# A change to a kernel

A Trainium2 kernel in raw Bass. Each change is traced through the code before it is run; then its result is given, and at the end why.

## The inputs

From the reference program:

~~~python
kernel_name = 'mk_adaln_attn_ffn_d1_seqx_r4_9a31cd'
~~~

The reference program's inputs, by name, type and shape:

~~~text
x: float32 [4, 512, 256]
cond_256: float32 [4, 64]
L0_cond_q_right: float32 [4, 64]
L0_cond_spectral_gate: float32 [1, 1, 1, 64]
L0_attn_Wq: float32 [256, 256]
L0_attn_bq: float32 [256]
L0_attn_Wk: float32 [256, 256]
L0_attn_bk: float32 [256]
L0_attn_Wv: float32 [256, 256]
L0_attn_bv: float32 [256]
L0_cond2_Wq: float32 [256, 256]
L0_cond2_Wk: float32 [256, 256]
L0_cond2_Wv: float32 [256, 256]
L0_cond2_Wo: float32 [256, 256]
L0_cond2_g1w: float32 [256, 64]
L0_cond2_g1b: float32 [256]
L0_cond2_b1w: float32 [256, 64]
L0_cond2_b1b: float32 [256]
L0_cond2_g2w: float32 [256, 64]
L0_cond2_g2b: float32 [256]
L0_cond2_b2w: float32 [256, 64]
L0_cond2_b2b: float32 [256]
L0_cond2_gate_w: float32 [1024, 256]
L0_cond2_hid_w: float32 [1024, 256]
L0_cond2_out_w: float32 [256, 1024]
L0_ffn_weight_int8: int8 [256, 256]
L0_ffn_weight_scale: float32 [256, 1]
L0_ffn_bias: float32 [256]
~~~

## The kernel

This version passes the check below. Parts that the changes do not touch are left out, as marked.

~~~python
from contextlib import ExitStack
import numpy as np
import concourse.bass as bass
from concourse import mybir
ALU = mybir.AluOpType
ACT = mybir.ActivationFunctionType
AX = mybir.AxisListType
F32 = mybir.dt.float32
F32R = mybir.dt.float32r
BF16 = mybir.dt.bfloat16
I32 = mybir.dt.int32
I8 = mybir.dt.int8
P = 128
B, T, D = 4, 512, 256
C = D // P
NT = T // P
HEADS, DH = 16, 16
HG = 4
GROUPS = HEADS // HG
HID = 1024
NF = HID // P
QD = 64
DT = 64
EPS_Q, EPS_N, EPS_S = 1e-8, 1e-6, 1e-5
MASKED = -3e38
ROUND = 1.5 * 2.0 ** 23
RSQRT_SEED = 0x5F3759DF
PARTS = 3
Q_RUNS = [(0, 3), (0, 2), (0, 1)]
K_RUNS = [(0, 3), (1, 3), (2, 3)]
ROWS = DH * 6
SHIFT = 2
M_ORDER = []
for _u in range(HEADS * NT):
    M_ORDER.append(("max", _u))
    if _u % (HG * NT) == 1 and _u > HG * NT:
        M_ORDER.append(("turn", _u // (HG * NT) - 1))
M_ORDER.append(("turn", GROUPS - 1))
NM = len(M_ORDER)
M_TURN = [M_ORDER.index(("turn", g)) for g in range(GROUPS)]
M_AHEAD = 32
STEPS = GROUPS * NT * 2
Q_AFTER_F = 2
M_BEHIND = {4: (1, 1, 1, 1, 2, 1), 5: (1, 1, 1, 1, 2, 2), 6: (1, 1, 1, 1, 2, 2), 7: (1, 2, 1, 2, 2, 1)}
DOWN_LAG = 2
STK = 16 * 7
M_AHEAD_FIRST = 20
def m_schedule(first):
    at, plan = M_AHEAD_FIRST if first else M_AHEAD, []
    for t in range(STEPS):
        n = 3 if first and t < 8 else 2
        plan.append(list(range(at, min(at + n, NM))))
        at = min(at + n, NM)
    return plan
def rotation_tables():
    sl = np.array([[1, -1, -1, -1], [1, 1, -1, 1], [1, 1, 1, -1], [1, -1, 1, 1]], np.float32)
    sr = np.array([[1, -1, -1, -1], [1, 1, 1, -1], [1, -1, 1, 1], [1, 1, -1, 1]], np.float32)
    conj = np.array([1, -1, -1, -1], np.float32)
    sr = sr * np.array([[conj[k ^ j] for j in range(4)] for k in range(4)], np.float32)
    return sl, sr
def build(nc, xT, rot, cst, wa, ba, bv, wq2, wo, wg, wu, wd, gbw, gbb, condT, w8, ws8, onesr, out):
    with ExitStack() as ctx:
        def sb(name, shape, dt=F32, c=ctx):
            return c.enter_context(nc.sbuf_tensor(name, shape, dt))
        def sem(name):
            return ctx.enter_context(nc.semaphore(name))
        pairs = [ctx.enter_context(nc.psum_tensor(f"banks{2 * i}{2 * i + 1}", [P, 2, 512], F32)) for i in range(4)]
        bank = [pairs[i // 2][:, i % 2, :] for i in range(8)]
        w1h, w1l = sb("w1h", [P, C, 3 * D], F32R), sb("w1l", [P, C, 3 * D], F32R)
        mih, mil = sb("mih", [P, C, D], F32R), sb("mil", [P, C, D], F32R)
        w2h, w2l = sb("w2h", [P, C, 3 * D], F32R), sb("w2l", [P, C, 3 * D], F32R)
        woh, wol = sb("woh", [P, C, D], F32R), sb("wol", [P, C, D], F32R)
        wgh, wgl = sb("wgh", [P, C, HID], F32R), sb("wgl", [P, C, HID], F32R)
        wuh, wul = sb("wuh", [P, C, HID], F32R), sb("wul", [P, C, HID], F32R)
        wdh, wdl = sb("wdh", [P, NF, D], F32R), sb("wdl", [P, NF, D], F32R)
        w8b = sb("w8b", [P, C, D], BF16)
        ident = sb("ident", [P, P])
        mask = sb("mask", [P, P])
        onesc = sb("onesc", [P, 2])
        bv16 = sb("bv16", [P, D])
        bqk = sb("bqk", [P, 4])
        gball = sb("gball", [P, B, 8])
        gb1, gb2 = sb("gb1", [P, 4]), sb("gb2", [P, 4])
        sc8 = sb("sc8", [P, 4])
        small = sb("small", [P, 80])
        xf = sb("xf", [P, C, T])
        sqr = sb("sqr", [P, 2, T])
        xh, xl = sb("xh", [P, C, T], F32R), sb("xl", [P, C, T], F32R)
        x1b, x3b = sb("x1b", [P, C, T]), sb("x3b", [P, C, T])
        vx = sb("vx", [P, NT, HEADS, 2 * DH])
        onat, oraw = sb("onat", [P, NT, D]), sb("oraw", [P, 2, T])
        nm1, z1, rz1 = small[:, 0:4], small[:, 4:8], small[:, 8:12]
        nsum, nxs, nseed, nsq, nt_, nr = (small[:, 12 + 4 * i:16 + 4 * i] for i in range(6))
        amax, acur, gmax, xsc, xinv = (small[:, 36 + i:37 + i] for i in range(5))
        rzos = [small[:, 44:60], small[:, 60:76]]
        nmx = sb("nmx", [P, 2, HG * NT])
        nb = sb("nb", [HG * NT, 2, SHIFT, P], BF16)
        def scope(*tensors):
            with ExitStack() as c:
                got = [sb(*t, c=c) for t in tensors]
            return got
        h1h, h1l, h2h, h2l, sg, hf, swh, swl = scope(
            ("h1h", [P, C, T], F32R), ("h1l", [P, C, T], F32R), ("h2h", [P, C, T], F32R), ("h2l", [P, C, T], F32R),
            ("sg", [P, 2, T], F32), ("hf", [P, 2, T], F32), ("swh", [P, 3, T], F32R), ("swl", [P, 3, T], F32R))
        SL = T + 384 + 256 + 128
        _a, _b, _c, _d, pf, vt, ph, pl = scope(
            ("pad0", [P, C, T], F32), ("pad1", [P, C, T], F32), ("pad2", [P, C, T], F32), ("pad3", [P, C, T], F32),
            ("pf", [P, SL], F32), ("vt", [P, NT, D], F32), ("ph", [P, SL], F32R), ("pl", [P, SL], F32R))
        (p2,) = scope(("p2", [P, 4, HG, T], F32))
        st1, st2, sto, rott, cstt, gbwt, condt, gbbt, bvt, w8i, mt_, mi_ = scope(
            ("st1", [P, C, 3 * D], F32), ("st2", [P, C, 3 * D], F32), ("sto", [P, C, D], F32),
            ("rott", [P, 140], F32), ("cstt", [P, 136], F32), ("gbwt", [DT, 4, D], F32), ("condt", [DT, B], F32),
            ("gbbt", [P, 8], F32), ("bvt", [P, D], F32), ("w8i", [P, C, D // 4], I32), ("mt_", [P, C, D], F32),
            ("mi_", [P, C, D], F32))
        ctx.enter_context(nc.sbuf_tensor("region1", [P, 36 * 256], F32))
        qs, ks = scope(("qs", [ROWS + SHIFT, HEADS, T], BF16), ("ks", [ROWS + SHIFT, HEADS, T], BF16))
        q1h, q1l, v1h, v1l = scope(("q1h", [P, 4, T], F32R), ("q1l", [P, 4, T], F32R),
                                   ("v1h", [P, NT, D], F32R), ("v1l", [P, NT, D], F32R))
        xr1, xr3 = scope(("xr1", [P, B - 1, C, T], F32), ("xr3", [P, B - 1, C, T], F32))
        ctx.enter_context(nc.sbuf_tensor("region2", [P, 32 * 256], F32))
        (qp,) = scope(("qp", [P, 4, 3, T], BF16))
        oh, ol = scope(("oh", [P, C, T], F32R), ("ol", [P, C, T], F32R))
        q8, yt = scope(("q8", [P, 2, C, T], BF16), ("yt", [P, 4, T], F32))
        ctx.enter_context(nc.sbuf_tensor("region3", [P, 12 * 256], F32))
        x1d = nc.dram_tensor("x1d", [B, P, C, T], F32).ap()
        x3d = nc.dram_tensor("x3d", [B, P, C, T], F32).ap()
        qpd = nc.dram_tensor("qpd", [C, 2, PARTS, P, T], BF16).ap()
        rowd = nc.dram_tensor("rowd", [GROUPS, SHIFT, HG * T], BF16).ap()
        ld_rot, ld_cst, ld_w1, ld_misc, ld_w2, ld_wo, ld_w8 = (sem(f"ld_{n}") for n in ("rot", "cst", "w1", "misc", "w2", "wo", "w8"))
        ld_st = [sem("ld_stage0"), sem("ld_stage1")]
        su_dve, su_act, su_pe, su_pool = sem("su_dve"), sem("su_act"), sem("su_pe"), sem("su_pool")
        x_in, xh_ok, xl_ok = sem("x_in"), sem("xh_ok"), sem("xl_ok")
        x1_out, x3_out, y_out, re_in = sem("x1_out"), sem("x3_out"), sem("y_out"), [sem(f"re_in{i}") for i in range(3)]
        qkv1_ps, qk1h_ok, qk1l_ok, vt_ok, v1h_ok, v1l_ok = (sem(n) for n in ("qkv1_ps", "qk1h_ok", "qk1l_ok", "vt_ok", "v1h_ok", "v1l_ok"))
        lg_ps, masked_ok, nm1_ok, p1_ok, rz1_ok, ph_ok, pl_ok = (sem(n) for n in ("lg_ps", "masked_ok", "nm1_ok", "p1_ok", "rz1_ok", "ph_ok", "pl_ok"))
        x1_ps, x1_ok = sem("x1_ps"), sem("x1_ok")
        nrm = [dict((n, sem(f"{n}_{k}")) for n in ("sq_ok", "sqs_ok", "sum_ps", "chain", "bc_ps", "hf_ok", "hh_ok", "hl_ok", "gb_ok")) for k in (1, 2)]
        qkv2_ps, qa_ok, r_ok, qb_ok, qc_ok, vx_ok = (sem(n) for n in ("qkv2_ps", "qa_ok", "r_ok", "qb_ok", "qc_ok", "vx_ok"))
        qp_out, stk = [sem("qp_out0"), sem("qp_out1")], [sem(f"stk{g}") for g in range(GROUPS)]
        m_ps, m_ok, nb_ok = sem("m_ps"), sem("m_ok"), sem("nb_ok")
        row_out, row_in = sem("row_out"), [sem("row_in0"), sem("row_in1")]
        st_ps, exp_ok, pv_ps, oraw_ok, ot_ps, rzo_ok, on_ok = (sem(n) for n in ("st_ps", "exp_ok", "pv_ps", "oraw_ok", "ot_ps", "rzo_ok", "on_ok"))
        of_ps, oh_ok, ol_ok, wo_ps, x2_ok = (sem(n) for n in ("of_ps", "oh_ok", "ol_ok", "wo_ps", "x2_ok"))
        g_ps, u_ps, sg_ok, hf_ok, swh_ok, swl_ok, d_ps, x3_ok, am_ok = (sem(n) for n in ("g_ps", "u_ps", "sg_ok", "hf_ok", "swh_ok", "swl_ok", "d_ps", "x3_ok", "am_ok"))
        gmax_ok, xs_ok, ra_ok, rb_ok, q8_ok, y_ps, yt_ok, y_ok = (sem(n) for n in ("gmax_ok", "xs_ok", "ra_ok", "rb_ok", "q8_ok", "y_ps", "yt_ok", "y_ok"))
        block = ctx.enter_context(nc.Block())
        def jcols(j):
            at = sum(T - P * i for i in range(j))
            return at, at + T - P * j
        @block.sync
        def _(sp):
            sp.dma_start(rott[:, :], rot).then_inc(ld_rot, 16)
            sp.dma_start(cstt[:, :], cst[:, 0:136]).then_inc(ld_rot, 16)
            sp.dma_start(st1[:, :, :], wa.rearrange("(k p) o -> p k o", p=P)).then_inc(ld_w1, 16)
            sp.dma_start(xf[:, :, :], xT[0].rearrange("(k p) t -> p k t", p=P)).then_inc(x_in, 16)
            for dst, src in ((ident[:, :], cst[:, 136:136 + P]), (mask[:, :], cst[:, 136 + P:136 + 2 * P]),
                             (onesc[:, :], cst[:, 136 + 2 * P:138 + 2 * P]), (bqk[:, :], ba), (bvt[:, :], bv),
                             (gbwt[:, :, :], gbw), (condt[:, :], condT), (gbbt[:, :], gbb), (sc8[:, :], ws8)):
                sp.dma_start(dst, src).then_inc(ld_misc, 16)
            sp.dma_start(st2[:, :, :], wq2.rearrange("(k p) o -> p k o", p=P)).then_inc(ld_w2, 16)
            sp.dma_start(sto[:, :, :], wo.rearrange("(k p) o -> p k o", p=P)).then_inc(ld_wo, 16)
            sp.dma_start(w8i[:, :, :], w8.rearrange("(k p) o -> p k o", p=P)).then_inc(ld_w8, 16)
            def row(n, g):
                sp.wait_ge(m_ok, n * NM + M_TURN[g] + 1)
                sp.dma_start(rowd[g].rearrange("s (r l) -> r s l", l=P), nb[:, g % 2, :, :]).then_inc(row_out, 16)
                sp.wait_ge(row_out, n * 16 * GROUPS + 16 * (g + 1))
                sp.dma_start(qs[ROWS:ROWS + SHIFT, HG * g:HG * (g + 1), :],
                             rowd[g].rearrange("s (h l) -> s h l", l=T)).then_inc(row_in[g % 2], 16)
            def body(old, new):
                if new is not None:
                    sp.wait_ge(x1_ok, new * 4 + 4)
                    sp.dma_start(x1d[new], x1b[:, :, :]).then_inc(x1_out, 16)
                    for ct in range(C):
                        sp.wait_ge(qc_ok, new * 4 + 2 * ct + 2)
                        sp.dma_start(qpd[ct].rearrange("o s p t -> p (o s) t"),
                                     qp[:, 2 * ct:2 * ct + 2, :, :].rearrange("p o s t -> p (o s) t")).then_inc(qp_out[ct], 16)
                        for g in (2 * ct, 2 * ct + 1):
                            sp.dma_start(ks[ROWS:ROWS + SHIFT, HG * g:HG * (g + 1), :], onesr).then_inc(stk[g], 16)
                        sp.wait_ge(qp_out[ct], new * 16 + 16)
                        for g in (2 * ct, 2 * ct + 1):
                            for op, stack, runs in ((0, qs, Q_RUNS), (1, ks, K_RUNS)):
                                at = 0
                                for a, b in runs:
                                    rows = qpd[ct, op, a:b].rearrange("s (d h) t -> (s d) h t", d=DH)
                                    sp.dma_start(stack[at:at + DH * (b - a), HG * g:HG * (g + 1), :],
                                                 rows[:, HG * (g % 2):HG * (g % 2 + 1), :]).then_inc(stk[g], 16)
                                    at += DH * (b - a)
                    row(new, 0)
                if old is not None and new is not None:
                    sp.wait_ge(x3_ok, old * 2 + 2)
                    sp.dma_start(x3d[old], x3b[:, :, :]).then_inc(x3_out, 16)
                if new is not None:
                    row(new, 1)
                    sp.wait_ge(nrm[0]["hh_ok"], new * 2 + 2)
                    sp.wait_ge(nrm[0]["hl_ok"], new * 2 + 2)
                    nxt = new + 1
                    sp.dma_start(xf[:, :, :], xT[nxt].rearrange("(k p) t -> p k t", p=P)).then_inc(x_in, 16)
                    row(new, 2)
                    row(new, 3)
            body(None, 0)
            with sp.Fori(0, B - 1) as i:
                body(i, i + 1)
            sp.wait_ge(pv_ps, B * STEPS)
            for b in range(B - 1):
                sp.dma_start(xr3[:, b, :, :], x3d[b]).then_inc(re_in[b], 16)
                sp.dma_start(xr1[:, b, :, :], x1d[b]).then_inc(re_in[b], 16)
            for k in range(B * C):
                b = (k // C + B - 1) % B
                sp.wait_ge(y_ok, k + 1)
                src = x1b[:, k % C, :] if b == B - 1 else xr1[:, b, k % C, :]
                sp.dma_start(out[b, P * (k % C):P * (k % C + 1), :], src).then_inc(y_out, 16)
            sp.wait_ge(y_out, 16 * B * C)
            sp.wait_ge(x1_out, 16 * B)
            sp.wait_ge(x3_out, 16 * (B - 1))
            sp.wait_ge(x_in, 16 * (B + 1))
        @block.tensor
        def _(pe):
            def mm(o, l, r, start, stop):
                return nc.tensor.matmul(o, l, r, start=start, stop=stop)
            def mm3(o, lh, ll, rh, rl, start, stop):
                mm(o, lh, rh, start, False)
                mm(o, lh, rl, False, False)
                return mm(o, ll, rh, False, stop)
            def norm_sum(k, n, bk):
                s = nrm[k]
                pe.wait_ge(s["sqs_ok"], n + 1)
                for tt in range(NT):
                    last = mm(bank[bk][:, tt:tt + 1], sqr[:, 0, P * tt:P * (tt + 1)], onesc[:, 0:1], True, True)
                last.then_inc(s["sum_ps"], 1)
            def norm_spread(k, n, bk):
                s = nrm[k]
                pe.wait_ge(s["chain"], n * CH + CH)
                for tt in range(NT):
                    last = mm(bank[bk][:, P * tt:P * (tt + 1)], nr[:, tt:tt + 1].broadcast_to([P, P]), ident[:, :], True, True)
                last.then_inc(s["bc_ps"], 1)
            def max_entry(n, p):
                bk = bank[4 + p % 2]
                if p >= 2:
                    pe.wait_ge(m_ok, n * NM + p - 1)
                else:
                    pe.wait_ge(vx_ok, n * 2 + p + 1)
                kind, u = M_ORDER[p]
                if kind == "max":
                    g, c, lt = u // (HG * NT), u % (HG * NT) // NT, u % NT
                    h = HG * g + c
                    if u % (HG * NT) == 0:
                        pe.wait_ge(stk[g], n * STK + STK)
                    mm(bk[:, :], qs[0:ROWS, h, P * lt:P * (lt + 1)], ks[0:ROWS, h, :], True, True).then_inc(m_ps, 1)
                else:
                    pe.wait_ge(m_ok, n * NM + M_ORDER.index(("max", (u + 1) * HG * NT - 1)) + 1)
                    nc.tensor.transpose(bk[0:HG * NT, 0:P], nmx[:, u % 2, :], ident[:, :]).then_inc(m_ps, 1)
            def pv(n, q):
                g, mt, pair = q // 8, q % 8 // 2, q % 2
                if q % 8 == 0 and g >= 2:
                    pe.wait_ge(on_ok, n * GROUPS + g - 1)
                for j in range(2):
                    c = 2 * pair + j
                    last = mm(bank[6 + g % 2][32 * c:32 * c + 32, :], vx[:, mt, HG * g + c, :], p2[:, q // 2 % 4, c, :],
                              mt == 0, mt == NT - 1)
                last.then_inc(pv_ps, 1)
            def turn_o(n, g):
                pe.wait_ge(oraw_ok, n * GROUPS + g + 1)
                for lt in range(NT):
                    last = nc.tensor.transpose(bank[6 + g % 2][:, P * lt:P * (lt + 1)], oraw[:, g % 2, P * lt:P * (lt + 1)], ident[:, :])
                last.then_inc(ot_ps, 1)
            pe.wait_ge(ld_misc, 16 * 9)
            for i in range(8):
                last = mm(bank[0][:, 4 * i:4 * i + 4], gbwt[:, i // 2, P * (i % 2):P * (i % 2 + 1)], condt[:, :], True, True)
            last.then_inc(su_pe, 1)
            pe.wait_ge(su_dve, SU_MT)
            pe.wait_ge(ld_w1, 16)
            for ct in range(C):
                for half, (c0, c1) in enumerate(((0, 2 * D), (2 * D, 3 * D))):
                    for kt in range(C):
                        last = mm(bank[1 + 2 * ct + half][:, 0:c1 - c0], mt_[:, kt, P * ct:P * (ct + 1)], st1[:, kt, c0:c1],
                                  kt == 0, kt == C - 1)
                    last.then_inc(su_pe, 1)
            def body(old, new):
                if new is not None:
                    pe.wait_ge(xh_ok, new + 1)
                    pe.wait_ge(xl_ok, new + 1)
                    if old is None:
                        pe.wait_ge(su_dve, SU_W1)
                for u in range(4):
                    if old is not None and u == 1:
                        pe.wait_ge(exp_ok, old * STEPS + STEPS)
                        pv(old, STEPS - 1)
                    if old is not None and u == 3:
                        turn_o(old, GROUPS - 1)
                    if new is not None:
                        for kt in range(C):
                            last = mm3(bank[u][:, :], w1h[:, kt, P * u:P * (u + 1)], w1l[:, kt, P * u:P * (u + 1)],
                                       xh[:, kt, :], xl[:, kt, :], kt == 0, kt == C - 1)
                        last.then_inc(qkv1_ps, 1)
                if old is not None:
                    pe.wait_ge(on_ok, old * GROUPS + GROUPS)
                    for ct in range(C):
                        for lt in range(NT):
                            last = nc.tensor.transpose(bank[6 + ct][:, P * lt:P * (lt + 1)], onat[:, lt, P * ct:P * (ct + 1)], ident[:, :])
                        last.then_inc(of_ps, 1)
                if new is not None:
                    for vv in range(2):
                        for j in range(2):
                            tt = 2 * vv + j
                            for kt in range(C):
                                last = mm3(bank[4 + vv][:, D * j:D * (j + 1)], xh[:, kt, P * tt:P * (tt + 1)], xl[:, kt, P * tt:P * (tt + 1)],
                                           w1h[:, kt, 2 * D:3 * D], w1l[:, kt, 2 * D:3 * D], kt == 0, kt == C - 1)
                        last.then_inc(qkv1_ps, 1)
                if old is not None:
                    pe.wait_ge(oh_ok, old * 2 + 2)
                    pe.wait_ge(ol_ok, old * 2 + 2)
                    for m in range(C):
                        for kt in range(C):
                            last = mm3(bank[6 + m][:, :], woh[:, kt, P * m:P * (m + 1)], wol[:, kt, P * m:P * (m + 1)],
                                       oh[:, kt, :], ol[:, kt, :], kt == 0, kt == C - 1)
                        last.then_inc(wo_ps, 1)
                if new is not None:
                    pe.wait_ge(qk1l_ok, new * 4 + 4)
                    for jt in range(NT):
                        for ct in range(C):
                            last = mm3(bank[jt][:, 0:T - P * jt], q1h[:, 2 + ct, P * jt:P * (jt + 1)], q1l[:, 2 + ct, P * jt:P * (jt + 1)],
                                       q1h[:, ct, P * jt:T], q1l[:, ct, P * jt:T], ct == 0, ct == C - 1)
                        last.then_inc(lg_ps, 1)
                if old is not None:
                    norm_sum(1, old, 6)
                if new is not None:
                    pe.wait_ge(vt_ok, new * 2 + 2)
                    for m in range(C):
                        for kt in range(C):
                            mm3(bank[4 + m][:, :], mih[:, kt, P * m:P * (m + 1)], mil[:, kt, P * m:P * (m + 1)],
                                xh[:, kt, :], xl[:, kt, :], kt == 0, False)
                    pe.wait_ge(v1h_ok, new * 2 + 2)
                    pe.wait_ge(v1l_ok, new * 2 + 2)
                    if old is not None:
                        norm_spread(1, old, 6)
                    for jt in range(NT):
                        pe.wait_ge(ph_ok, new * NT + jt + 1)
                        pe.wait_ge(pl_ok, new * NT + jt + 1)
                        a, b = jcols(jt)
                        for m in range(C):
                            last = mm3(bank[4 + m][:, P * jt:T], v1h[:, jt, P * m:P * (m + 1)], v1l[:, jt, P * m:P * (m + 1)],
                                       ph[:, a:b], pl[:, a:b], False, jt == NT - 1)
                            if jt == NT - 1:
                                last.then_inc(x1_ps, 1)
                elif old is not None:
                    norm_spread(1, old, 6)
                def down(f):
                    pe.wait_ge(swh_ok, old * NF + f + 1)
                    pe.wait_ge(swl_ok, old * NF + f + 1)
                    for m in range(C):
                        last = mm3(bank[6 + m][:, :], wdh[:, f, P * m:P * (m + 1)], wdl[:, f, P * m:P * (m + 1)],
                                   swh[:, f % 3, :], swl[:, f % 3, :], f == 0, f == NF - 1)
                    last.then_inc(d_ps, 1)
                if old is not None:
                    if new is None or not isinstance(old, int):
                        pe.wait_ge(su_pool, SU_POOL)
                ahead = iter(range(M_AHEAD if old is not None else M_AHEAD_FIRST))
                def m_behind(f, part):
                    if new is not None and f in M_BEHIND:
                        for p in [next(ahead, None) for _ in range(M_BEHIND[f][part])]:
                            if p is not None:
                                max_entry(new, p)
                def qk2(u):
                    op, ct = u % 2, u // 2
                    if u >= 2:
                        pe.wait_ge(r_ok, new * 4 + u - 1)
                    c0 = D * op + P * ct
                    for kt in range(C):
                        if u == 0:
                            pe.wait_ge(nrm[0]["hh_ok"], new * 2 + kt + 1)
                            pe.wait_ge(nrm[0]["hl_ok"], new * 2 + kt + 1)
                        last = mm3(bank[4 + u % 2][:, :], w2h[:, kt, c0:c0 + P], w2l[:, kt, c0:c0 + P],
                                   h1h[:, kt, :], h1l[:, kt, :], kt == 0, kt == C - 1)
                    last.then_inc(qkv2_ps, 1)
                for f in range(NF):
                    for j, (wh, wl, s) in enumerate(((wgh, wgl, g_ps), (wuh, wul, u_ps))):
                        if old is not None and f >= 2:
                            pe.wait_ge(sg_ok if j == 0 else hf_ok, old * NF + f - 1)
                        for kt in range(C):
                            if old is not None:
                                if f == 0 and j == 0:
                                    pe.wait_ge(nrm[1]["hh_ok"], old * 2 + kt + 1)
                                    pe.wait_ge(nrm[1]["hl_ok"], old * 2 + kt + 1)
                                last = mm3(bank[2 * (f % 2) + j][:, :], wh[:, kt, P * f:P * (f + 1)], wl[:, kt, P * f:P * (f + 1)],
                                           h2h[:, kt, :], h2l[:, kt, :], kt == 0, kt == C - 1)
                                if kt == C - 1:
                                    last.then_inc(s, 1)
# ... lines 388 to 421 left out
                for t in range(STEPS):
# ... lines 423 to 427 left out
                    for j in range(2):
                        h = HG * g + 2 * pair + j
                        last = mm(bank[2 * (t % 2) + j][:, :], ks[:, h, P * mt:P * (mt + 1)], qs[:, h, :], True, True)
                    last.then_inc(st_ps, 1)
                    for p in plan[t][:1]:
# ... lines 433 to 454 left out
        def _(act):
            def copy(o, i):
                return nc.scalar.activation(o, i, ACT.Copy)
# ... lines 458 to 469 left out
            def body(old, new):
# ... lines 471 to 489 left out
                    def scaled(jt):
                        a, b = jcols(jt)
                        act.wait_ge(rz1_ok, new * NT + jt + 1)
                        nc.scalar.activation(ph[:, a:b], pf[:, a:b], ACT.Copy, scale=rz1[:, jt:jt + 1]).then_inc(ph_ok, 1)
# ... lines 494 to 503 left out
                def norm_high(k, n, gb, high):
                    for ct in range(C):
                        act.wait_ge(nrm[k]["hf_ok"], n * 2 + ct + 1)
                        nc.scalar.activation(high[:, ct, :], xf[:, ct, :], ACT.Identity, bias=gb[:, 2 + ct:3 + ct]).then_inc(nrm[k]["hh_ok"], 1)
# ... lines 508 to 514 left out
                def silu(f):
                    act.wait_ge(g_ps, old * NF + f + 1)
                    if f >= 2:
                        act.wait_ge(hf_ok, old * NF + f - 1)
                    nc.scalar.activation(sg[:, f % 2, :], bank[2 * (f % 2)][:, :], ACT.Silu).then_inc(sg_ok, 1)
                def high(f):
                    act.wait_ge(hf_ok, old * NF + f + 1)
                    if f >= 3:
                        act.wait_ge(d_ps, old * NF + f - 2)
                    copy(swh[:, f % 3, :], hf[:, f % 2, :]).then_inc(swh_ok, 1)
                for f in range(NF):
# ... lines 526 to 531 left out
                    if f == Q_AFTER_F and new is not None:
                        def second(u):
                            act.wait_ge(r_ok, new * 4 + u + 1)
                            copy(qp[:, u, 1, :], sqr[:, u % 2, :]).then_inc(qb_ok, 1)
                        for u in range(4):
                            act.wait_ge(qkv2_ps, new * 6 + u + 1)
                            copy(qp[:, u, 2 * (u % 2), :], bank[4 + u % 2][:, :]).then_inc(qa_ok, 1)
                            if u >= 1:
                                second(u - 1)
                        second(3)
                        for vv in range(2):
                            act.wait_ge(qkv2_ps, new * 6 + 5 + vv)
                            copy(vx[:, 2 * vv:2 * vv + 2, :, 0:DH],
                                 bank[4 + vv][:, :].rearrange("p (t h d) -> p t h d", t=2, d=DH)).then_inc(vx_ok, 1)
                if old is not None:
                    high(NF - 1)
# ... lines 548 to 574 left out
        def _(dve):
            def tt(o, a, b, op):
                return nc.vector.tensor_tensor(o, a, b, op)
            def rsqrt(x, y, s, base):
                w = x.shape[1]
                nc.vector.tensor_scalar(y.bitcast(I32), x.bitcast(I32), -0.5, float(RSQRT_SEED), ALU.mult, ALU.add).then_inc(s, 1)
                at = base + 1
                for _ in range(3):
                    dve.wait_ge(s, at)
                    tt(nsq[:, 0:w], y, y, ALU.mult).then_inc(s, 1)
                    dve.wait_ge(s, at + 1)
                    nc.vector.scalar_tensor_tensor(nt_[:, 0:w], nsq[:, 0:w], -0.5, x, ALU.mult, ALU.mult).then_inc(s, 1)
                    dve.wait_ge(s, at + 2)
                    nc.vector.scalar_tensor_tensor(y, nt_[:, 0:w], 1.5, y, ALU.add, ALU.mult).then_inc(s, 1)
                    at = at + 3
                return at
            def norm_rsqrt(k, n, bk):
                s = nrm[k]
                dve.wait_ge(s["sum_ps"], n + 1)
                nc.vector.tensor_scalar(nxs, bank[bk][:, 0:NT], 1.0 / D, EPS_N, ALU.mult, ALU.add).then_inc(s["chain"], 1)
                dve.wait_ge(s["chain"], n * CH + 1)
                rsqrt(nxs, nr, s["chain"], n * CH + 1)
            def norm_apply(k, n, bk, src, gb):
                s = nrm[k]
                dve.wait_ge(s["gb_ok"], n + 1)
                dve.wait_ge(s["bc_ps"], n + 1)
                for ct in range(C):
                    nc.vector.scalar_tensor_tensor(xf[:, ct, :], src[:, ct, :], gb[:, ct:ct + 1], bank[bk][:, :],
                                                   ALU.mult, ALU.mult).then_inc(s["hf_ok"], 1)
            def norm_low(k, n, gb, high, low):
                s = nrm[k]
                for ct in range(C):
                    dve.wait_ge(s["hh_ok"], n * 2 + ct + 1)
                    nc.vector.scalar_tensor_tensor(low[:, ct, :], xf[:, ct, :], gb[:, 2 + ct:3 + ct], high[:, ct, :].bitcast(F32),
                                                   ALU.add, ALU.subtract).then_inc(s["hl_ok"], 1)
            def normalise(n, g):
                dve.wait_ge(ot_ps, n * GROUPS + g + 1)
                rzo = rzos[g % 2]
                o = bank[6 + g % 2][:, :].rearrange("p (t c e) -> p t c e", t=NT, c=HG)
                nc.vector.reciprocal(rzo.rearrange("p (t c e) -> p t c e", t=NT, e=1), o[:, :, :, DH:DH + 1]).then_inc(rzo_ok, 1)
                dve.wait_ge(rzo_ok, n * GROUPS + g + 1)
                tt(onat[:, :, HG * DH * g:HG * DH * (g + 1)].rearrange("p t (c e) -> p t c e", c=HG), o[:, :, :, 0:DH],
                   rzo.rearrange("p (t c e) -> p t c e", t=NT, e=1).broadcast_to([P, NT, HG, DH]), ALU.mult).then_inc(on_ok, 1)
            def max_entry(n, p):
                dve.wait_ge(m_ps, n * NM + p + 1)
                bk = bank[4 + p % 2]
                kind, u = M_ORDER[p]
                if kind == "max":
                    i = u % (HG * NT)
                    nc.vector.tensor_reduce(nmx[:, u // (HG * NT) % 2, i:i + 1], bk[:, :], AX.X, ALU.max, negate=True).then_inc(m_ok, 1)
                else:
                    if u >= 2:
                        dve.wait_ge(row_out, n * 16 * GROUPS + 16 * (u - 1))
                    nc.vector.tensor_copy(nb[:, u % 2, 0, :], bk[0:HG * NT, 0:P]).then_inc(nb_ok, 1)
                    dve.wait_ge(nb_ok, n * GROUPS + u + 1)
                    tt(nb[:, u % 2, 1, :], bk[0:HG * NT, 0:P], nb[:, u % 2, 0, :], ALU.subtract).then_inc(m_ok, 1)
            k = [0]
            def step(ins):
                k[0] += 1
                ins.then_inc(su_dve, 1)
                dve.wait_ge(su_dve, k[0])
# ... lines 636 to 656 left out
            step(nc.vector.tensor_scalar(coef, coef, a2[:, 0:1], None, ALU.mult))
            step(tt(mt_[:, :, :].rearrange("p k (j d) -> p (k j) d", d=QD), delta.unsqueeze(1).broadcast_to([P, 8, QD]),
                    coef[:, 8:16].unsqueeze(2).broadcast_to([P, 8, QD]), ALU.mult))
            assert k[0] == SU_MT
            step(tt(coef[:, 0:8], coef[:, 0:8], diag, ALU.add))
            step(tt(mi_[:, :, :].rearrange("p k (j d) -> p (k j) d", d=QD), delta.unsqueeze(1).broadcast_to([P, 8, QD]),
                    coef[:, 0:8].unsqueeze(2).broadcast_to([P, 8, QD]), ALU.mult))
            assert k[0] == SU_MI
            dve.wait_ge(su_act, 1)
# ... lines 666 to 668 left out
            dve.wait_ge(su_pe, 1)
            step(tt(gball[:, :, :], bank[0][:, 0:32].rearrange("p (i b) -> p b i", b=B), gbbt[:, :].unsqueeze(1).broadcast_to([P, B, 8]), ALU.add))
            for ct in range(C):
                for half, (c0, c1) in enumerate(((0, 2 * D), (2 * D, 3 * D))):
# ... lines 673 to 686 left out
            def body(old, new):
                def low1(u):
                    dve.wait_ge(qk1h_ok, new * 4 + u + 1)
                    nc.vector.scalar_tensor_tensor(q1l[:, u, :], bank[u][:, :], bqk[:, u:u + 1], q1h[:, u, :].bitcast(F32),
                                                   ALU.add, ALU.subtract).then_inc(qk1l_ok, 1)
                if new is not None:
                    nc.vector.tensor_copy(gb1[:, :].unsqueeze(1), gball[:, bass.ds(new, 1), 0:4]).then_inc(nrm[0]["gb_ok"], 1)
                    low1(0)
                    low1(1)
                if old is not None:
                    nc.vector.tensor_copy(gb2[:, :].unsqueeze(1), gball[:, bass.ds(old, 1), 4:8]).then_inc(nrm[1]["gb_ok"], 1)
                    normalise(old, GROUPS - 1)
                if new is not None:
                    low1(2)
# ... lines 701 to 705 left out
                if new is not None:
                    for vv in range(2):
                        dve.wait_ge(qkv1_ps, new * 6 + 5 + vv)
                        nc.vector.scalar_tensor_tensor(vt[:, 2 * vv:2 * vv + 2, :], bank[4 + vv][:, :].rearrange("p (t d) -> p t d", d=D), 1.0 / 16,
                                                       bv16[:, :].unsqueeze(1).broadcast_to([P, 2, D]), ALU.mult, ALU.add).then_inc(vt_ok, 1)
                if old is not None:
                    for m in range(C):
                        dve.wait_ge(wo_ps, old * 2 + m + 1)
                        tt(x3b[:, m, :], bank[6 + m][:, :], x1b[:, m, :], ALU.add).then_inc(x2_ok, 1)
                def column_max(jt):
                    dve.wait_ge(lg_ps, new * NT + jt + 1)
                    tt(bank[jt][:, 0:P], bank[jt][:, 0:P], mask[:, :], ALU.add).then_inc(masked_ok, 1)
                    dve.wait_ge(masked_ok, new * NT + jt + 1)
                    nc.vector.tensor_reduce(nm1[:, jt:jt + 1], bank[jt][:, 0:T - P * jt], AX.X, ALU.max, negate=True).then_inc(nm1_ok, 1)
                def column_sum(jt):
                    dve.wait_ge(p1_ok, new * NT + jt + 1)
                    nc.vector.reciprocal(rz1[:, jt:jt + 1], z1[:, jt:jt + 1]).then_inc(rz1_ok, 1)
                def low_p(jt):
                    a, b = jcols(jt)
                    dve.wait_ge(ph_ok, new * NT + jt + 1)
                    nc.vector.scalar_tensor_tensor(pl[:, a:b], pf[:, a:b], rz1[:, jt:jt + 1], ph[:, a:b].bitcast(F32),
                                                   ALU.mult, ALU.subtract).then_inc(pl_ok, 1)
# ... lines 728 to 754 left out
                def product(f):
                    dve.wait_ge(sg_ok, old * NF + f + 1)
                    dve.wait_ge(u_ps, old * NF + f + 1)
                    if f >= 2:
                        dve.wait_ge(swh_ok, old * NF + f - 1)
                        dve.wait_ge(swl_ok, old * NF + f - 1)
                    tt(hf[:, f % 2, :], bank[2 * (f % 2) + 1][:, :], sg[:, f % 2, :], ALU.mult).then_inc(hf_ok, 1)
                if new is not None:
                    dve.wait_ge(x1_ok, new * 4 + 4)
                    tt(sqr[:, 0, :], sqr[:, 0, :], sqr[:, 1, :], ALU.add).then_inc(nrm[0]["sqs_ok"], 1)
                ahead = iter(range(M_AHEAD if old is not None else M_AHEAD_FIRST))
                def m_behind(f, parts):
                    if new is not None and f in M_BEHIND:
                        for p in [next(ahead, None) for _ in range(sum(M_BEHIND[f][i] for i in parts))]:
                            if p is not None:
                                max_entry(new, p)
                for f in range(NF):
# ... lines 772 to 779 left out
                    if f == Q_AFTER_F and new is not None:
                        for u in range(4):
                            dve.wait_ge(qa_ok, new * 4 + u + 1)
                            if u >= 2:
                                dve.wait_ge(qb_ok, new * 4 + u - 1)
                                dve.wait_ge(qc_ok, new * 4 + u - 1)
                            tt(sqr[:, u % 2, :], bank[4 + u % 2][:, :], qp[:, u, 2 * (u % 2), :], ALU.subtract).then_inc(r_ok, 1)
                    m_behind(f, (4, 5))
                if old is not None:
# ... lines 789 to 791 left out
                def largest():
                    dve.wait_ge(x3_ok, old * 2 + 2)
                    nc.vector.tensor_reduce(acur, x3b[:, :, :], AX.XY, ALU.max, apply_absolute_value=True).then_inc(am_ok, 1)
                    dve.wait_ge(am_ok, old * 2 + 1)
                    tt(amax, amax, acur, ALU.max).then_inc(am_ok, 1)
# ... lines 797 to 820 left out
            def quantise(k):
                b = (k + B - 1) % B
                if b != B - 1:
                    dve.wait_ge(re_in[b], 32)
                src = x3b[:, :, :] if b == B - 1 else xr3[:, b, :, :]
                tmp = xf if k % 2 == 0 else sqr
                if k >= 2:
                    dve.wait_ge(y_ps, 2 * k - 2)
# ... lines 829 to 833 left out
            def finish(k):
                b = (k // C + B - 1) % B
                x1 = x1b[:, k % C, :] if b == B - 1 else xr1[:, b, k % C, :]
                dve.wait_ge(yt_ok, k + 1)
                tt(x1, x1, yt[:, k % 4, :], ALU.add).then_inc(y_ok, 1)
# ... lines 839 to 846 left out
        def _(pool):
            def low(o, a, b):
                return nc.gpsimd.tensor_tensor(o, a, b, ALU.subtract)
# ... lines 850 to 857 left out
            def load(i):
                dst = stage[i % 2] if chunks[i][3] is None else stage[i % 2].rearrange("p (f o) -> p f o", o=D)
                pool.dma_start(dst, chunks[i][0]).then_inc(ld_st[i % 2], 16)
            load(0)
# ... lines 862 to 867 left out
            def split(i):
                pool.wait_ge(ld_st[i % 2], 16 * (i // 2 + 1))
                _, wh, wl, dd = chunks[i]
                src = stage[i % 2] if dd is None else stage[i % 2].rearrange("p (f o) -> p f o", o=D)
                nc.gpsimd.tensor_scalar(wh, src, 0.0, 1.0, ALU.add, ALU.mult).then_inc(su_pool, 1)
                pool.wait_ge(su_pool, 2 + 2 * i)
                low(wl, src, wh.bitcast(F32)).then_inc(su_pool, 1)
                if i + 2 < len(chunks):
                    pool.wait_ge(su_pool, 3 + 2 * i)
                    load(i + 2)
            def body(old, new):
# ... lines 879 to 882 left out
                for f in range(NF):
                    if old is not None and f >= 1:
                        low_h(old, f - 1)
                    if f == Q_AFTER_F and new is not None:
                        for u in range(4):
                            pool.wait_ge(qb_ok, new * 4 + u + 1)
                            low(qp[:, u, 2 - 2 * (u % 2), :], sqr[:, u % 2, :], qp[:, u, 1, :]).then_inc(qc_ok, 1)
                if old is not None:
                    low_h(old, NF - 1)
# ... lines 892 to 897 left out
            def low_h(old, f):
                pool.wait_ge(swh_ok, old * NF + f + 1)
                low(swl[:, f % 3, :], hf[:, f % 2, :], swh[:, f % 3, :].bitcast(F32)).then_inc(swl_ok, 1)
# ... lines 901 to 906 left out
CH = 11
SU_MT = 23
SU_MI = 25
SU_W1 = 32
SU_W2 = 33
SU_ALL = 36
SU_POOL = 1 + 2 * 12
def kernel(**inputs):
# ... lines 915 to 923 left out
    for p2 in range(2):
        rows = hh == p2
        for kt in range(2):
            x = 2 * kt + p2
            for a in range(4):
                for k in range(4):
                    lq[rows, 0, kt, a, k], rq[rows, 0, kt, a, k], sg[rows, 0, kt, a, k] = q[a ^ k], r[k ^ x], sl[a, k] * sr[k, x]
                    lq[rows, 1, kt, a, k], rq[rows, 1, kt, a, k], sg[rows, 1, kt, a, k] = q[x ^ k], r[k ^ a], sl[x, k] * sr[k, a]
    gate = g["L0_cond_spectral_gate"].reshape(QD)
    rot = np.zeros((P, 140), np.float32)
# ... lines 934 to 944 left out
    col = lambda v: v.reshape(C, P).T
    dh = np.arange(D).reshape(C, HEADS // C, DH).transpose(0, 2, 1).reshape(D)
    arrays = {
        "xT": cc(np.concatenate([g["x"], g["x"][:1]]).transpose(0, 2, 1)),
        "rot": rot, "cst": cst,
        "wa": cc(np.concatenate([g["L0_attn_Wq"], g["L0_attn_Wk"], g["L0_attn_Wv"]], axis=1)),
        "ba": cc(np.concatenate([col(g["L0_attn_bq"]), col(g["L0_attn_bk"])], axis=1)),
        "bv": cc(np.broadcast_to(g["L0_attn_bv"], (P, D))),
        "wq2": cc(np.concatenate([g["L0_cond2_Wq"].T[:, dh], g["L0_cond2_Wk"].T[:, dh], g["L0_cond2_Wv"].T], axis=1)),
        "wo": cc(g["L0_cond2_Wo"].T),
        "wg": cc(g["L0_cond2_gate_w"].T), "wu": cc(g["L0_cond2_hid_w"].T), "wd": cc(g["L0_cond2_out_w"].T),
        "gbw": cc(np.stack([g[f"L0_cond2_{n}w"].T for n in ("g1", "b1", "g2", "b2")], axis=1)),
        "gbb": cc(np.concatenate([col(g[f"L0_cond2_{n}b"]) for n in ("g1", "b1", "g2", "b2")], axis=1)),
        "condT": cc(q.T),
        "w8": cc(g["L0_ffn_weight_int8"].T).view(np.int32),
        "ws8": cc(np.concatenate([col(g["L0_ffn_weight_scale"].reshape(D)), col(g["L0_ffn_bias"])], axis=1)),
        "onesr": np.ones((SHIFT, HG, T), mybir.dt.np(BF16)),
    }
    nc = bacc.Bacc("TRN2", target_bir_lowering=False, num_devices=1)
    args = [nc.dram_tensor(n, a.shape, mybir.dt.from_np(a.dtype), kind="ExternalInput").ap() for n, a in arrays.items()]
    out = nc.dram_tensor("out", (B, D, T), F32, kind="ExternalOutput").ap()
# ... lines 966 to 969 left out
~~~

## The check

Each version is built for the chip and then run in the instruction-level simulator with its race detector on. The run must end, and the outputs must be finite and agree with the reference within bounds. A version can fail by a data race, a semaphore race, a deadlock, NaN or inf, wrong values, a read of memory that it has not written, or a refusal by the build. The simulator fills memory that was never written with NaN and refuses most reads of bytes that still belong to an earlier tile. The race detector takes semaphore waits and drains, with what follows from them, as order. Queue order serves between TensorE's matmuls and transposes, except in the row-tile case below; on another engine it does not order a compute instruction's write after an earlier compute instruction's read, whatever the distance. It also counts as data races, when nothing orders them, two engines on one PSUM bank and 32-partition quadrant, reads included; two matmuls from different row tiles of one tiling mode into one bank and quadrant; and two Pool instructions in which different Q7 cores both read or both write the same 16 partitions, the cores being counted from each operand's start partition. A wait on an engine's compute instruction covers its earlier compute instructions. Most reads of SBUF or PSUM bytes last written under another tensor's name are refused, padding included.

## Change 1, to the kernel above

~~~diff
--- before.py
+++ after.py
@@ -26,8 +26,6 @@
 ROUND = 1.5 * 2.0 ** 23
 RSQRT_SEED = 0x5F3759DF
 PARTS = 3
-Q_RUNS = [(0, 3), (0, 2), (0, 1)]
-K_RUNS = [(0, 3), (1, 3), (2, 3)]
 ROWS = DH * 6
 SHIFT = 2
 M_ORDER = []
@@ -43,7 +41,7 @@
 Q_AFTER_F = 2
 M_BEHIND = {4: (1, 1, 1, 1, 2, 1), 5: (1, 1, 1, 1, 2, 2), 6: (1, 1, 1, 1, 2, 2), 7: (1, 2, 1, 2, 2, 1)}
 DOWN_LAG = 2
-STK = 16 * 7
+STK = 16 * 6
 M_AHEAD_FIRST = 20
 def m_schedule(first):
     at, plan = M_AHEAD_FIRST if first else M_AHEAD, []
@@ -136,7 +134,7 @@
         x1_ps, x1_ok = sem("x1_ps"), sem("x1_ok")
         nrm = [dict((n, sem(f"{n}_{k}")) for n in ("sq_ok", "sqs_ok", "sum_ps", "chain", "bc_ps", "hf_ok", "hh_ok", "hl_ok", "gb_ok")) for k in (1, 2)]
         qkv2_ps, qa_ok, r_ok, qb_ok, qc_ok, vx_ok = (sem(n) for n in ("qkv2_ps", "qa_ok", "r_ok", "qb_ok", "qc_ok", "vx_ok"))
-        qp_out, stk = [sem("qp_out0"), sem("qp_out1")], [sem(f"stk{g}") for g in range(GROUPS)]
+        qp_out, stk = [sem("q_out"), sem("k_out")], [sem(f"stk{g}") for g in range(GROUPS)]
         m_ps, m_ok, nb_ok = sem("m_ps"), sem("m_ok"), sem("nb_ok")
         row_out, row_in = sem("row_out"), [sem("row_in0"), sem("row_in1")]
         st_ps, exp_ok, pv_ps, oraw_ok, ot_ps, rzo_ok, on_ok = (sem(n) for n in ("st_ps", "exp_ok", "pv_ps", "oraw_ok", "ot_ps", "rzo_ok", "on_ok"))
@@ -171,20 +169,28 @@
                     sp.wait_ge(x1_ok, new * 4 + 4)
                     sp.dma_start(x1d[new], x1b[:, :, :]).then_inc(x1_out, 16)
                     for ct in range(C):
-                        sp.wait_ge(qc_ok, new * 4 + 2 * ct + 2)
-                        sp.dma_start(qpd[ct].rearrange("o s p t -> p (o s) t"),
-                                     qp[:, 2 * ct:2 * ct + 2, :, :].rearrange("p o s t -> p (o s) t")).then_inc(qp_out[ct], 16)
+                        for op in range(2):
+                            sp.wait_ge(qc_ok, new * 4 + 2 * ct + op + 1)
+                            sp.dma_start(qpd[ct, op].rearrange("s p t -> p s t"), qp[:, 2 * ct + op, :, :]).then_inc(qp_out[op], 16)
                         for g in (2 * ct, 2 * ct + 1):
                             sp.dma_start(ks[ROWS:ROWS + SHIFT, HG * g:HG * (g + 1), :], onesr).then_inc(stk[g], 16)
-                        sp.wait_ge(qp_out[ct], new * 16 + 16)
-                        for g in (2 * ct, 2 * ct + 1):
-                            for op, stack, runs in ((0, qs, Q_RUNS), (1, ks, K_RUNS)):
-                                at = 0
-                                for a, b in runs:
-                                    rows = qpd[ct, op, a:b].rearrange("s (d h) t -> (s d) h t", d=DH)
-                                    sp.dma_start(stack[at:at + DH * (b - a), HG * g:HG * (g + 1), :],
-                                                 rows[:, HG * (g % 2):HG * (g % 2 + 1), :]).then_inc(stk[g], 16)
-                                    at += DH * (b - a)
+                        def stack_rows(op, g):
+                            parts = qpd[ct, op].rearrange("s (d h) t -> s d h t", d=DH)[:, :, HG * (g % 2):HG * (g % 2 + 1), :]
+                            stack, heads = (qs, ks)[op], slice(HG * g, HG * (g + 1))
+                            if op == 0:
+                                twice = parts[0:2].rearrange("s d h t -> (s d) h t").unsqueeze(0).broadcast_to([2, 2 * DH, HG, T])
+                                sp.dma_start(stack[0:4 * DH, heads, :], twice).then_inc(stk[g], 16)
+                            else:
+                                for i in range(2):
+                                    twice = parts[1 + i:2 + i].broadcast_to([2, DH, HG, T])
+                                    sp.dma_start(stack[2 * DH * i:2 * DH * (i + 1), heads, :], twice).then_inc(stk[g], 16)
+                            sp.dma_start(stack[4 * DH:ROWS, heads, :], parts[0:3:2]).then_inc(stk[g], 16)
+                        sp.wait_ge(qp_out[0], new * 32 + 16 * ct + 16)
+                        stack_rows(0, 2 * ct)
+                        sp.wait_ge(qp_out[1], new * 32 + 16 * ct + 16)
+                        stack_rows(1, 2 * ct)
+                        stack_rows(0, 2 * ct + 1)
+                        stack_rows(1, 2 * ct + 1)
                     row(new, 0)
                 if old is not None and new is not None:
                     sp.wait_ge(x3_ok, old * 2 + 2)
~~~

### Trace

1. Hunks in order.
 - `Q_RUNS` and `K_RUNS` go.
 - `STK` goes from 112 to 96.
 - The two `qp_out` semaphores are renamed `q_out`/`k_out`, and their index changes meaning from ct to op.
 - In the `sync` body, one store of both operands' parts per ct becomes two, one per op, each with its own `qc_ok` wait.
 - The twelve run loads per ct (three per op and g) become calls of `stack_rows`. These touch `qs`, `ks` rows 0 to 95, `qpd`, `stk[g]` and the waits on `qp_out`.

2. Which part is which? ACT writes the leading part with `copy(qp[:, u, 2 * (u % 2), :], ...)`, the middle part at index 1, and Pool writes the rest at `2 - 2 * (u % 2)`.
 - For q (u even): index 0 is high, 1 middle, 2 low.
 - For k (u odd): index 2 is high, 1 middle, 0 low.
 - Old q stack in 16-row blocks, from (0,3),(0,2),(0,1): h, m, l, h, m, h.
 - Old k stack, from (0,3),(1,3),(2,3): l, m, h, m, h, h.
 - Old products: hl, mm, lh, hm, mh, hh.

3. New q stack. `parts[0:2]` flattened is h, m (32 rows). Broadcast twice, it fills rows 0 to 63 as h, m, h, m. `parts[0:3:2]` gives indices 0 and 2, so rows 64 to 95 are h, l.
 New k stack. i=0 takes `parts[1:2]` twice, so rows 0 to 31 are m, m. i=1 takes `parts[2:3]` twice, so rows 32 to 63 are h, h. The last DMA gives indices 0 and 2, so rows 64 to 95 are l, h.
 Products by block: hm, mm, hh, mh, hl, lh. This is the same set of six, each once. Only the order of fp32 addition inside one contraction differs, which is rounding. Both the max matmul and the score matmul read these rows 0 to 95.

4. Are row and head order within a block kept? The old view was `"s (d h) t -> (s d) h t"` with d=16, h=8, then heads `HG * (g % 2)` onward. The new one splits to s d h t and slices the same heads. For g=3: heads 4..7 of ct=1 go to stack heads 12..15, as before. Can `(s d)` merge after the slice? The d stride is 8*512 = 4096 elements and the s stride is 128*512 = 65536 = 16*4096, so it is one uniform step of count 32. It merges.

5. Element counts and shapes. Destination `stack[0:64, heads, :]` holds 64*4*512 = 131072; the source [2,32,4,512] holds 131072. For k, destination [32,4,512] is 65536 and source [2,16,4,512] is 65536. The last DMA also has 65536 on both sides. The ranks differ (3 against 4), so does the DMA allow that? The Trainium skill's DMA page takes each access pattern's slowest dim separately and picks an engine count dividing both, so the two sides carry their own shapes. Whether the builder compares shapes is not shown by the printed code, whose earlier DMAs all match in rank. This stays a residual risk, not a finding.

6. Does any SBUF side step partitions in a later dim, which the Trainium skill's DMA rules say mis-addresses? The destination is `stack[a:b, heads, :]`, with partitions in dim 0 alone. The zero step and the d/s dims are on the DRAM source, and a source may repeat. No destination element is named twice. The leading broadcast of 2 limits the engine count to two, which is slow but not wrong. Descriptors: with runs of 512 or 2048 elements there are at most a few hundred, far below 65,535.

7. `parts[1 + i:2 + i].broadcast_to([2, DH, HG, T])` widens a size-1 leading dim, which is the same kind of widening as `rzo...broadcast_to`. `parts[0:3:2]` needs a stepped slice: start 0, step 2, count 2, last index 2 of 3, in bounds. The s stride becomes 131072 elements with d 4096; these do not merge, so the source has dims s, d and a merged h-t run of 2048, three in all. That is a modest pattern.

8. The stores. `qpd[ct, op]` is [3,128,512], rearranged to [128,3,512]; `qp[:, 2 * ct + op, :, :]` is [128,3,512]. These match. Is the wait `new * 4 + 2 * ct + op + 1` enough? For ct=0, op=0 it is 1. Pool's `low` for u=0 waited for `qb_ok` 1, which is ACT's middle copy of u=0, issued after ACT's leading copy of u=0. A wait on ACT's instruction covers its earlier ones, so all three parts of u=0 are done. For ct=1, op=1 the value is 4, with the same argument for u=3. Later writes to `qp` for u+1 are to other bytes than the DMA reads.

9. `qp_out` counts. In body 0, ct=0, each semaphore gets 16, and the waits are 0+0+16 = 16 on both. With ct=1 each gets to 32, and the waits are 16+16 = 32. In body 1 the waits are 48 and 64, and in body 3 (last) they are 112 and 128. The total is 4*32 = 128. Can a wait be met by a mix of two DMAs? The ct=1 stores are issued after both ct=0 waits have passed, so each semaphore has one DMA in flight. No ambiguity arises.

10. DRAM read after write: `stack_rows(0, 2 * ct)` reads only `qpd[ct, 0]` after the wait on `qp_out[0]`. The first k load comes after the wait on `qp_out[1]`. The loads for g = 2ct+1 come after both. Closed.

11. `stk[g]` count: ones 1, q 1+1 = 2, k 2+1 = 3, in total 6, or 96. `STK = 16 * 6` and PE waits for `n * STK + STK`: 96, 192, 288, 384. Every DMA of the body must have landed in full to reach that, provided none of the next body's is in flight. The next body's are issued after its `qc_ok`, which follows PE's `qkv2` of that body, behind the `stk` waits of the previous one on the in-order PE. That holds for all four g, because `max_entry` waits on each.

12. Is a stack overwritten too early? `qs`, `ks` share space with `q1h`, `v1h` and the others. All stack loads and `onesr` still come after `qc_ok` reached `new * 4 + 2 * ct + 2`, since the op loop issues both stores first. The value that gated these writes before gates them still. Only the q store moved earlier, and it touches `qp` and `qpd[ct, 0]`. The previous readers of `qpd[ct, 0]` are the last body's loads, landed by the `stk` waits of step 11.

13. Rewrite of `qp` in the next body, or of `oh`/`ol` over it: SP waited for both `qp_out` values before the loads, and PE's `stk` wait for g=3 follows them. Everything PE signals afterwards is therefore behind both stores, for both ops and both ct. If a left-out line waits on `qp_out` with the old counts, it would be weaker, but this chain holds without it.

14. `row(new, g)` writes rows 96 and 97, and the ones rows also sit at 96 and 97 of `ks`. Neither overlaps rows 0 to 95. The row store depends on `m_ok`, unchanged. The matmul over 98 rows finds all rows written: 0-63, 64-95, 96-97. No hole is left.

15. Weighing: products, counts, order and coverage all close. The riskiest new access is the broadcast load from `qpd` whose rank differs from its destination; equal element counts (131072 and 65536) and a destination that keeps its partitions in dim 0 close it as far as the printed code allows. The remaining doubt is a builder refusal over shape or the stepped slice. The forecast is a pass.

Verdict before the run: it passes the check (chance of passing: 80 in 100).

### Result

The version passed the check.

## Why change 1 passed

A near version failed with a semaphore race:

~~~text
SemaphoreRace: SP (I-77) waits for semaphore $161 qp_out0 >= 16, which can be met by SP (I-71) (incremented it to 16) and also by SP (I-73) (incremented it to 32): on hardware the wait may pass after either.
~~~

From that version to this one:

~~~diff
--- before.py
+++ after.py
@@ -135,5 +135,5 @@
         nrm = [dict((n, sem(f"{n}_{k}")) for n in ("sq_ok", "sqs_ok", "sum_ps", "chain", "bc_ps", "hf_ok", "hh_ok", "hl_ok", "gb_ok")) for k in (1, 2)]
         qkv2_ps, qa_ok, r_ok, qb_ok, qc_ok, vx_ok = (sem(n) for n in ("qkv2_ps", "qa_ok", "r_ok", "qb_ok", "qc_ok", "vx_ok"))
-        qp_out, stk = [sem("qp_out0"), sem("qp_out1")], [sem(f"stk{g}") for g in range(GROUPS)]
+        qp_out, stk = [sem("q_out"), sem("k_out")], [sem(f"stk{g}") for g in range(GROUPS)]
         m_ps, m_ok, nb_ok = sem("m_ps"), sem("m_ok"), sem("nb_ok")
         row_out, row_in = sem("row_out"), [sem("row_in0"), sem("row_in1")]
@@ -172,5 +172,5 @@
                         for op in range(2):
                             sp.wait_ge(qc_ok, new * 4 + 2 * ct + op + 1)
-                            sp.dma_start(qpd[ct, op].rearrange("s p t -> p s t"), qp[:, 2 * ct + op, :, :]).then_inc(qp_out[ct], 16)
+                            sp.dma_start(qpd[ct, op].rearrange("s p t -> p s t"), qp[:, 2 * ct + op, :, :]).then_inc(qp_out[op], 16)
                         for g in (2 * ct, 2 * ct + 1):
                             sp.dma_start(ks[ROWS:ROWS + SHIFT, HG * g:HG * (g + 1), :], onesr).then_inc(stk[g], 16)
@@ -186,7 +186,7 @@
                                     sp.dma_start(stack[2 * DH * i:2 * DH * (i + 1), heads, :], twice).then_inc(stk[g], 16)
                             sp.dma_start(stack[4 * DH:ROWS, heads, :], parts[0:3:2]).then_inc(stk[g], 16)
-                        sp.wait_ge(qp_out[ct], new * 32 + 16)
+                        sp.wait_ge(qp_out[0], new * 32 + 16 * ct + 16)
                         stack_rows(0, 2 * ct)
-                        sp.wait_ge(qp_out[ct], new * 32 + 32)
+                        sp.wait_ge(qp_out[1], new * 32 + 16 * ct + 16)
                         stack_rows(1, 2 * ct)
                         stack_rows(0, 2 * ct + 1)
~~~

The easiest break is the handover through DRAM: `stack_rows(0, 2 * ct)` reads `qpd[ct, 0]` while the k store may still be in flight. `.then_inc(qp_out[op], 16)` with `sp.wait_ge(qp_out[0], new * 32 + 16 * ct + 16)` keeps it right. Each semaphore has one store in flight, and the ct=1 stores are issued only after both ct=0 waits, so 16, 32, then 48 and 64 in the next body each name one store.

The near version put both stores on `qp_out[ct]` and waited for `new * 32 + 16`. Its message names that: the wait on `qp_out0 >= 16` can be met by I-71 or by I-73, likely the q and k stores of ct=0. The rule is in the message, and the Trainium skill's DMA page gives the reason: stores finish independently, and two in flight on one semaphore can fill each other's count. On a chip the q loads could then read `qpd` too early (not run). Its second wait, for 32, was sound.

The values hold because the new stacks pair as hm, mm, hh, mh, hl, lh, the same six products as before, each once, and six DMAs per group match `STK = 16 * 6`.

The trace in hindsight. The forecast was right. Step 9 decided it: it asked whether a mix of two stores can meet a wait, and closed that with one DMA in flight per semaphore, which is exactly what the near version lacked. Steps 2 and 3 close the products, step 10 the DRAM reads and step 11 the `stk` count of 96. Step 5 left open whether the builder takes a 4-dim source against a 3-dim destination, and steps 7 and 15 the stepped slice `parts[0:3:2]`; the pass settles both for the build and the simulator. The two-engine limit in step 6 concerns speed only and is not run.

To carry over. When one DMA store is split into several that are waited for separately, check that each increment which a partial wait does not count is ordered after that wait or after the increments it counts, and recount each threshold over the inner index and the outer loop.
